# Two-level Winograd kernel: all-plus outer weight combinations built by accumulating DMAs, reordered outer products, and a scheduler that models DVE/GpSimd contention

A Trainium2 kernel in Tile, reviewed for correctness before it was run.

## The reference

~~~python
import numpy as np
import jax
import jax.numpy as jnp
def _softmax(x, axis=-1):
    return jax.nn.softmax(x, axis=axis)
def _gelu(x):
    return jax.nn.gelu(x, approximate=True)
def _silu(x):
    return jax.nn.silu(x)
def _sigmoid(x):
    return jax.nn.sigmoid(x)
def _layernorm(x, axis=-1, eps=1e-5):
    m = jnp.mean(x, axis=axis, keepdims=True)
    v = jnp.var(x, axis=axis, keepdims=True)
    return (x - m) / jnp.sqrt(v + eps)
def _scatter_add(tgt, idx, src, axis=0):
    return tgt.at[idx].add(src)
def _segment_sum(src, seg, n):
    return jax.ops.segment_sum(src, seg, n)
kernel_name = 'mk_rec_standalone_d1_rec_572006'
def setup_inputs(seed: int = 0):
    np.random.seed(seed)
    _w = jnp.asarray
    def _rec_inputs():
        import jax
        import jax.numpy as jnp
        _rk = jax.random.key(seed)
        r_x = -0.000520686 + 1.00062 * jax.random.normal(jax.random.fold_in(_rk, 1), (1024, 512), jnp.float32)
        return r_x
    r_x = _rec_inputs()
    def _L0_rec_setup():
        import jax, jax.numpy as jnp
        import numpy as np
        FEATURE_SIZE = 512
        MODEL_SIZE = 512
        EMBEDDING_SIZE = 64
        BATCH = 4096
        key = jax.random.key(seed)
        k_x, k_w, k_lw, k_lb = jax.random.split(key, 4)
        x = jax.random.normal(k_x, (BATCH, FEATURE_SIZE), dtype=jnp.float32)
        weight = jax.random.uniform(k_w, (EMBEDDING_SIZE, FEATURE_SIZE, MODEL_SIZE), dtype=jnp.float32)
        bound = 1.0 / np.sqrt(FEATURE_SIZE)
        lin_w = jax.random.uniform(k_lw, (MODEL_SIZE, FEATURE_SIZE), dtype=jnp.float32, minval=-bound, maxval=bound)
        lin_b = jax.random.uniform(k_lb, (MODEL_SIZE,), dtype=jnp.float32, minval=-bound, maxval=bound)
        return {'x': x, 'weight': weight, 'lin_w': lin_w, 'lin_b': lin_b}
    _L0_rec_all = _L0_rec_setup()
    _L0_rec_in = {k: v for k, v in _L0_rec_all.items() if k in ('weight', 'lin_w', 'lin_b', )}
    del _L0_rec_all
    return {
        "r_x": r_x,
        "L0_rec_weight": _L0_rec_in["weight"],
        "L0_rec_lin_w": _L0_rec_in["lin_w"],
        "L0_rec_lin_b": _L0_rec_in["lin_b"],
    }
def reference(r_x, L0_rec_weight, L0_rec_lin_w, L0_rec_lin_b):
    import jax
    import jax.numpy as jnp
    def _L0_rec_ref(x, weight, lin_w, lin_b):
        import jax, jax.numpy as jnp
        import numpy as np
        FEATURE_SIZE = 512
        MODEL_SIZE = 512
        EMBEDDING_SIZE = 64
        BATCH = 4096
        out_lin = x @ lin_w.T + lin_b
        xv = jnp.einsum('bf,efm->bem', x, weight)
        zp = jnp.einsum('bf,efm->bem', jnp.square(x), jnp.square(weight))
        interaction = 0.5 * jnp.sum(jnp.square(xv) - zp, axis=1)
        return out_lin + interaction
    y = _L0_rec_ref(r_x, L0_rec_weight, L0_rec_lin_w, L0_rec_lin_b)
    return y
~~~

## The kernel before

This version passed the check below.

~~~python
import heapq
from collections import defaultdict
from contextlib import ExitStack
from types import SimpleNamespace
import concourse.bass as bass
import concourse.tile as tile
from concourse import mybir
from concourse.bass import ts
from concourse._compat import with_exitstack
F32 = mybir.dt.float32
AF = mybir.ActivationFunctionType
ALU = mybir.AluOpType
AX = mybir.AxisListType
P = 128
G = 2
ORDER = (1, 6, 2, 7, 4, 5, 3)
SLOT = {1: 0, 7: 1, 2: 2, 4: 3, 5: 4, 6: 5, 3: 6}
PLACE = {5: -6, 3: -2, 1: 0, 6: 3, 2: 4, 7: 6, 4: 9}
PE, DVE, ACT, POOL, SP = "PE", "DVE", "ACT", "POOL", "SP"
class Plan:
    HOP = 0.12
    def __init__(self):
        self.ops = []
        self.writer = {}
        self.readers = defaultdict(list)
    def add(self, costs, emit, reads=(), writes=(), key=None, land=0.0):
        op = SimpleNamespace(
            n=len(self.ops), costs=costs, emit=emit, key=key, land=land,
            deps=set(), succ=[], latest=None, ready=0.0, end=None,
        )
        for r in reads:
            if r in self.writer:
                op.deps.add(self.writer[r])
        for w in writes:
            op.deps.update(self.readers[w])
            if w in self.writer:
                op.deps.add(self.writer[w])
        for r in reads:
            self.readers[r].append(op.n)
        for w in writes:
            self.writer[w], self.readers[w] = op.n, []
        op.deps.discard(op.n)
        self.ops.append(op)
    def order(self, spare=6.0):
        ops = self.ops
        chain = sorted((o for o in ops if o.key is not None), key=lambda o: o.key)
        t = 0.0
        for o in chain:
            o.latest = t
            t += o.costs[PE]
        for o in reversed(ops):
            for d in o.deps:
                ops[d].succ.append(o.n)
        waiting = [len(o.succ) for o in ops]
        stack = [o for o in ops if not o.succ]
        while stack:
            o = stack.pop()
            latest = t if o.latest is None else o.latest
            cost = min(o.costs.values()) + o.land + self.HOP
            for x in o.succ:
                latest = min(latest, ops[x].latest - cost)
            o.latest = latest
            for d in o.deps:
                waiting[d] -= 1
                if not waiting[d]:
                    stack.append(ops[d])
        left = [len(o.deps) for o in ops]
        pending = {e: set() for e in (PE, ACT, DVE, POOL, SP)}
        free = dict.fromkeys(pending, 0.0)
        times = [0.0]
        done, late, nxt = [], 0.0, 0
        def release(o):
            for e in o.costs:
                pending[e].add(o.n)
        for o in ops:
            if not left[o.n]:
                release(o)
        def pick(e, now):
            if e == PE:
                if nxt < len(chain):
                    o = chain[nxt]
                    if not left[o.n] and o.ready <= now:
                        return o
                return None
            for n in sorted((n for n in pending[e] if ops[n].ready <= now),
                            key=lambda n: (ops[n].latest, n)):
                o = ops[n]
                if len(o.costs) > 1 and e == DVE and o.latest + late - now > spare:
                    continue
                until = now + o.costs[e]
                if not any(
                    now < ops[u].ready < until - 0.2
                    and ops[u].latest < o.latest
                    and ops[u].latest + late < until + 0.1
                    for u in pending[e]
                ):
                    return o
            return None
        while len(done) < len(ops):
            now = heapq.heappop(times)
            moved = True
            while moved:
                moved = False
                for e in pending:
                    if free[e] > now:
                        continue
                    o = pick(e, now)
                    if o is None:
                        continue
                    moved = True
                    if e == PE:
                        nxt += 1
                        late = max(late, now - o.latest)
                    free[e] = now + o.costs[e]
                    heapq.heappush(times, free[e])
                    o.end = free[e] + o.land
                    for f in o.costs:
                        pending[f].discard(o.n)
                    done.append((o, e))
                    for x in o.succ:
                        left[x] -= 1
                        ops[x].ready = max(ops[x].ready, o.end + self.HOP)
                        if not left[x]:
                            release(ops[x])
                            heapq.heappush(times, ops[x].ready)
        return done
@with_exitstack
def kernel_body(
    ctx: ExitStack,
    tc: tile.TileContext,
    xT: bass.AP,
    weight: bass.AP,
    lin_wT: bass.AP,
    lin_b: bass.AP,
    out: bass.AP,
):
    nc = tc.nc
    NG, NQ, _, NCB, KH, N = weight.shape
    B = xT.shape[1]
    M = out.shape[1]
    NB = B // P
    NK = 2 * KH
    MG = M // NG
    MI = MG // 4
    E = N // MI
    H = B // 2
    Q = B // 4
    sb = ctx.enter_context(tc.tile_pool(name="sb", bufs=1))
    dram = ctx.enter_context(
        tc.tile_pool(name="dram", bufs=1, space=bass.MemoryType.DRAM)
    )
    ps = ctx.enter_context(
        tc.tile_pool(name="ps", bufs=1, space=bass.MemoryType.PSUM)
    )
    ctx.enter_context(tc.manual_schedule())
    buf = {}
    def make(name, shape, pool=sb):
        buf[name] = pool.tile(shape, F32, tag=name, name=name)
        return name
    def ring(tag, n, shape, pool=sb):
        names = [make(f"{tag}_{i}", shape, pool) for i in range(n)]
        state = [0]
        def take():
            state[0] += 1
            return names[(state[0] - 1) % n]
        return take
    half = [P, 2, N]
    for i in range(1, 8):
        make(f"X{i}", [P, 7, Q])
    for q in ("w11", "w12", "w21", "w22a", "w22b", "T1", "T2"):
        for c in range(NCB):
            make(f"{q}.{c}", half)
    for pos in range(4):
        make(f"oa{pos}", half)
        make(f"ob{pos}", half)
    t_ring = {k: ring(f"t{k}", 2, [P, N]) for k in range(1, 5)}
    p5_ring, p53_ring = ring("p5", 2, half), ring("p53", 3, half)
    c_ring, wsq_ring = ring("c", 3, half), ring("wsq", 2, half)
    make("b1", [P, G, N], ps)
    make("b3", [P, G, N], ps)
    b2_ring = ring("b2", 2, [P, G, N], ps)
    acc_ring = ring("acc", 2, [P, NB, MG])
    w2_sum = sb.tile([P, NK, M], F32, tag="w2_sum", name="w2_sum")
    bias = sb.tile([P, M], F32, tag="bias", name="bias_sb")
    acc_dram = dram.tile([P, NB, M], F32, tag="accd", name="accd")
    lin_dram = dram.tile([P, NB, M], F32, tag="lind", name="lind")
    plan = Plan()
    engines = {DVE: nc.vector, POOL: nc.gpsimd}
    PAIR = 1.72
    def two_input(o, a, b, sub, size=1024, psum=False):
        costs = {DVE: 0.15 + 1.09 * size / 1024}
        if not psum:
            costs[POOL] = 0.2 + 2.25 * size / 1024
        def emit(e):
            f = engines[e].tensor_sub if sub else engines[e].tensor_add
            f(o, a, b)
        return costs, emit
    def whole(o, a, b, sub=False, only=None, psum=False):
        costs, emit = two_input(buf[o], buf[a], buf[b], sub, psum=psum)
        plan.add({e: c for e, c in costs.items() if only in (None, e)}, emit, (a, b), (o,))
    def act(o, i, func, reads, writes, cost=1.04):
        def emit(_):
            if func is None:
                nc.scalar.copy(o, i)
            else:
                nc.scalar.activation(o, i, func)
        plan.add({ACT: cost}, emit, reads, writes)
    def reduce(o, i, reads, writes):
        plan.add(
            {DVE: 1.22},
            lambda _: nc.vector.tensor_reduce(
                o, i.rearrange("p a (m e) -> p a m e", e=E), axis=AX.X, op=ALU.add
            ),
            reads, writes,
        )
    def dma(o, i, reads, writes, cost=2.4, land=1.5, queue=nc.sync):
        plan.add({SP: cost}, lambda _: queue.dma_start(o, i), reads, writes, land=land)
    x_src = xT.rearrange("(p k) b -> p k b", k=NK)
    lw_src = lin_wT.rearrange("(p k) m -> p k m", k=NK)
    nc.gpsimd.dma_start(bias, lin_b.partition_broadcast(P))
    for k in range(NK):
        q, r = divmod(k, KH)
        for h in range(2):
            name = f"oa{2 * h + q}"
            dma(buf[name][:, r, :], x_src[:, k, ts(h, H)], (), ((name, r),),
                1.2, 2.0, nc.sync if h == 0 else nc.scalar)
        dma(buf[f"ob{q}"][:, r, :], lw_src[:, k, :], (), ((f"ob{q}", r),), 1.2, 2.0)
    lin_banks = ["b1", "b3", "b2_0", "b2_1"]
    for k in range(NK):
        q, r = divmod(k, KH)
        for g, bank in enumerate(lin_banks):
            h = g // 2
            def emit(_, k=k, q=q, r=r, g=g, h=h, bank=bank):
                for j in range(G):
                    nc.tensor.matmul(
                        buf[bank][:, j, :],
                        buf[f"oa{2 * h + q}"][:, r, ts((g * G + j) % (NB // 2), P)],
                        buf[f"ob{q}"][:, r, :],
                        start=(k == 0),
                        stop=(k == NK - 1),
                    )
            plan.add({PE: PAIR}, emit, ((f"oa{2 * h + q}", r), (f"ob{q}", r)),
                     (bank,), key=-1000 + 4 * k + g)
    for g, bank in enumerate(lin_banks):
        o = ("ob2", "ob3", "c_0", "c_1")[g]
        for j in range(G):
            costs, emit = two_input(buf[o][:, j, :], buf[bank][:, j, :], bias, False, 512, True)
            plan.add(costs, emit, (bank,), ((o, j),))
        dma(lin_dram[:, ts(g, G), :], buf[o], ((o, 0), (o, 1)), (o,))
    def block4(i):
        return buf[f"X{i}"][:, 0:4, :].rearrange("p (k q) b -> p k (q b)", k=2)
    a_buf = {"A11": "oa0", "A12": "oa1", "A21": "oa2", "A22": "oa3"}
    def a_parts(*names):
        return tuple((a_buf[n], r) for n in names if n in a_buf for r in range(KH)) + tuple(
            n for n in names if n not in a_buf
        )
    def a_ap(n):
        return buf[a_buf[n]] if n in a_buf else block4(int(n[1]))
    for i, n in ((1, "A11"), (2, "A12"), (4, "A22")):
        act(block4(i), a_ap(n), None, a_parts(n), (f"X{i}",))
    for i, a, b, sub in ((5, "A21", "A22", 0), (6, "X5", "A11", 1), (7, "A11", "A21", 1), (3, "A12", "X6", 1)):
        costs, emit = two_input(block4(i), a_ap(a), a_ap(b), sub)
        plan.add(costs, emit, a_parts(a, b), (f"X{i}",))
    for i in ORDER:
        x = buf[f"X{i}"]
        a11, a21, a12, a22 = (x[:, s, :] for s in range(4))
        s1, s2, s4 = (x[:, s, :] for s in range(4, 7))
        for o, a, b, sub in ((s1, a21, a22, 0), (s2, s1, a11, 1), (s4, a12, s2, 1), (a21, a11, a21, 1)):
            costs, emit = two_input(o, a, b, sub, 256)
            plan.add(costs, emit, (f"X{i}",), (f"X{i}",))
    for n in a_buf.values():
        plan.add({SP: 0.0}, None, (), (n,) + tuple((n, r) for r in range(KH)))
    for n in ("ob0", "ob1", "ob2", "ob3", "c_0", "c_1"):
        plan.add({SP: 0.0}, None, (), (n, (n, 0), (n, 1)))
    QUAD = ("w11", "w12", "w21", "w22")
    def w(g, q):
        return q + "ab"[g % 2] if q == "w22" else q
    def load(g):
        for q in (0, 1, 3, 2):
            for c in range(NCB):
                n = f"{w(g, QUAD[q])}.{c}"
                dma(buf[n], weight[g, q][:, c], (), (n,))
    def outer_sum(g, which):
        o, a, b = {
            1: ("T1", "w12", "w11"),
            2: ("T2", w(g, "w22"), "T1"),
            3: ("w12", w(g, "w22"), "w12"),
            4: ("w21", "w21", "T2"),
        }[which]
        for c in range(NCB):
            whole(f"{o}.{c}", f"{a}.{c}", f"{b}.{c}", True, DVE)
    def w_squares(g, q):
        row, col = divmod(QUAD.index(q), 2)
        for c in range(NCB):
            n, sq = f"{w(g, q)}.{c}", wsq_ring()
            act(buf[sq], buf[n], AF.Square, (n,), (sq,), 1.07)
            m = g * MG + (2 * col + c) * MI
            reduce(w2_sum[:, ts(row, KH), m:m + MI], buf[sq], (sq,), (("w2", row, m),))
    def finish(g, i, n, pos):
        row, col = {2: (0, 0), 3: (0, 1), 4: (1, 0), 5: (1, 1)}[i]
        q, cc = divmod(pos, 2)
        b, m = (row * 2 + q) * G, (col * 2 + cc) * MI
        act(buf[n], buf[n], AF.Square, (n,), (n,), 1.07)
        reduce(buf[acc_name[g]][:, b:b + G, m:m + MI], buf[n], (n,), ((acc_name[g], i, pos),))
    ADDEND = {6: "oa", 2: "oa", 7: "ob", 4: "oa", 3: "ob"}
    TARGET = {1: "oa", 6: "ob", 2: "oa", 7: "oa", 3: "ob"}
    RHS = {1: "w11", 2: "w21", 3: "w22", 4: "w21", 5: "T1", 6: "T2", 7: "w12"}
    acc_name = {}
    acc_parts = [(i, pos) for i in (2, 3, 4, 5) for pos in range(4)]
    def tree(s, g, i):
        r = [f"{w(g, RHS[i])}.{c}" for c in range(NCB)]
        b11, b21, b12, b22 = (buf[r[c]][:, k, :] for c in range(NCB) for k in range(KH))
        t = {k: t_ring[k]() for k in range(1, 5)}
        for k, a, b, reads in (
            (1, b12, b11, (r[0], r[1])),
            (2, b22, buf[t[1]], (r[1], t[1])),
            (3, b22, b12, (r[1],)),
            (4, b21, buf[t[2]], (r[0], t[2])),
        ):
            costs, emit = two_input(buf[t[k]], a, b, True, 512)
            plan.add({POOL: costs[POOL]}, emit, reads, (t[k],))
        rhs = {
            1: (b11, r[0]), 2: (b21, r[0]), 3: (b22, r[1]), 4: (buf[t[4]], t[4]),
            5: (buf[t[1]], t[1]), 6: (buf[t[2]], t[2]), 7: (buf[t[3]], t[3]),
        }
        def product(p, b, first):
            op, name = rhs[p]
            def emit(_):
                for j in range(G):
                    nc.tensor.matmul(
                        buf[b][:, j, :], buf[f"X{i}"][:, SLOT[p], ts(j, P)], op,
                        start=first, stop=True, skip_group_check=True,
                    )
            plan.add({PE: PAIR}, emit, (name, f"X{i}", b), (b,), key=7 * s + PLACE[p])
        def copy(o, b):
            act(buf[o], buf[b], None, (b,), (o,))
        def target(pos):
            return f"{TARGET[i]}{pos}" if i in TARGET else c_ring()
        def outer_psum(b, pos):
            if i == 1:
                copy(f"oa{pos}", b)
            elif i == 5:
                for n in (f"oa{pos}", f"ob{pos}"):
                    whole(n, n, b, psum=True)
                finish(g, i, f"oa{pos}", pos)
            else:
                o = target(pos)
                whole(o, b, f"{ADDEND[i]}{pos}", psum=True)
                if i in (2, 4, 3):
                    finish(g, i, o, pos)
        def outer_sbuf(b, p, pos):
            if i == 1:
                whole(f"oa{pos}", b, p, psum=True)
            elif i == 5:
                whole(p, b, p, psum=True)
                for n in (f"oa{pos}", f"ob{pos}"):
                    whole(n, n, p)
                finish(g, i, f"oa{pos}", pos)
            else:
                a, o = f"{ADDEND[i]}{pos}", target(pos)
                z = p if o == a else o
                whole(z, b, p, psum=True)
                whole(o, z, a)
                if i in (2, 4, 3):
                    finish(g, i, o, pos)
        b2, p5, p53 = b2_ring(), p5_ring(), p53_ring()
        product(5, "b3", True)
        copy(p5, "b3")
        product(3, "b3", False)
        copy(p53, "b3")
        product(1, "b1", True)
        copy(b2, "b1")
        product(6, b2, False)
        outer_sbuf(b2, p53, 1)
        product(2, "b1", False)
        outer_psum("b1", 0)
        product(7, b2, False)
        outer_sbuf(b2, p5, 3)
        product(4, b2, False)
        outer_psum(b2, 2)
    for g in range(NG):
        acc_name[g] = acc_ring()
        load(g)
        outer_sum(g, 1)
        outer_sum(g, 2)
        w_squares(g, "w12")
        for idx, i in enumerate(ORDER):
            if i == 1:
                w_squares(g, "w11")
            if i == 2:
                w_squares(g, "w21")
            if i == 7:
                outer_sum(g, 3)
            if i == 4:
                outer_sum(g, 4)
            if i == 5:
                w_squares(g, "w22")
            tree(7 * g + idx, g, i)
        if g + 1 < NG:
            names = tuple((acc_name[g], *k) for k in acc_parts)
            dma(acc_dram[:, :, ts(g, MG)], buf[acc_name[g]], names, names + (("accd", g),))
    xe = {(h, q): (f"w11.{q}", f"w12.{q}")[h] for h in range(2) for q in range(2)}
    last = acc_name[NG - 1]
    edge = M - MG
    acc_all = ("T2.0", "T2.1", w(NG, "w22") + ".0", w(NG, "w22") + ".1")
    lin_all = ("w21.0", "w21.1", "T1.0", "T1.1")
    for (h, q), n in xe.items():
        dma(buf[n], x_src[:, ts(q, KH), ts(h, H)], (), (n,))
    for g in range(NB // G):
        n, a = lin_all[g], acc_all[g]
        dma(buf[a][:, :, 0:edge], acc_dram[:, ts(g, G), 0:edge],
            tuple(("accd", x) for x in range(NG - 1)), (a,))
        dma(buf[n], lin_dram[:, ts(g, G), :], (), (n,))
    for n in xe.values():
        plan.add(
            {DVE: 1.24},
            lambda _, x=buf[n]: nc.vector.scalar_tensor_tensor(
                x, x, -0.5, x, ALU.mult, ALU.mult
            ),
            (n,), (n,),
        )
    def add_acc(g, lo, hi, a, reads):
        l = buf[lin_all[g]][:, :, lo:hi]
        plan.add(
            {DVE: 0.15 + 1.09 * (hi - lo) / N},
            lambda _: nc.vector.scalar_tensor_tensor(l, a, 0.5, l, ALU.mult, ALU.add),
            reads + (lin_all[g],), (lin_all[g],),
        )
    for g in range(NB // G):
        add_acc(g, 0, edge, buf[acc_all[g]][:, :, 0:edge], (acc_all[g],))
    for g in range(NB // G):
        rows = {0: (2, 3), 1: (4, 5)}[g // 2]
        reads = tuple((last, i, 2 * (g % 2) + c) for i in rows for c in range(2))
        add_acc(g, edge, M, buf[last][:, ts(g, G), :], reads)
    out_dst = out.rearrange("(n p) m -> p n m", p=P)
    w2_parts = tuple(("w2", row, m * MI) for row in range(2) for m in range(M // MI))
    for g, bank in enumerate(("b3", "b1", "b2_0", "b2_1")):
        o = acc_all[g]
        h = g // 2
        for j in range(G):
            def emit(_, bank=bank, g=g, h=h, j=j):
                for k in range(NK):
                    nc.tensor.matmul(
                        buf[bank][:, j, :],
                        buf[xe[h, k // KH]][:, k % KH, ts((g * G + j) % (NB // 2), P)],
                        w2_sum[:, k, :],
                        start=(k == 0), stop=(k == NK - 1),
                    )
            plan.add({PE: 2 * PAIR}, emit, (xe[h, 0], xe[h, 1]) + w2_parts,
                     ((bank, j),) + ((bank,) if j == 0 else ()), key=1e6 + 2 * g + j)
            costs, emit = two_input(
                buf[o][:, j, :], buf[bank][:, j, :], buf[lin_all[g]][:, j, :], False, 512, True
            )
            plan.add(costs, emit, ((bank, j), lin_all[g], o), ((o, "out", j),))
            dma(out_dst[:, g * G + j, :], buf[o][:, j, :], ((o, "out", j),), ())
    for op, engine in plan.order():
        if op.emit:
            op.emit(engine)
def kernel(r_x, L0_rec_weight, L0_rec_lin_w, L0_rec_lin_b):
    import numpy as np
    import concourse.bacc as bacc
    from concourse.bass_utils import run_bass_kernel_spmd
    w = np.asarray(L0_rec_weight)
    n_e, n_f, n_m = w.shape
    p, n_k, width = 128, n_f // 128, 512
    m_in = width // n_e
    groups = n_m // (4 * m_in)
    w = w.reshape(n_e, p, 2, n_k // 2, groups, 2, 2, m_in).transpose(4, 2, 5, 1, 6, 3, 7, 0)
    arrays = {
        "xT": np.ascontiguousarray(np.asarray(r_x).T),
        "weight": np.ascontiguousarray(w).reshape(groups, 4, p, 2, n_k // 2, width),
        "lin_wT": np.ascontiguousarray(np.asarray(L0_rec_lin_w).T),
        "lin_b": np.ascontiguousarray(L0_rec_lin_b),
    }
    nc = bacc.Bacc("TRN2", target_bir_lowering=False, num_devices=1)
    args = [
        nc.dram_tensor(n, a.shape, F32, kind="ExternalInput").ap()
        for n, a in arrays.items()
    ]
    shape = (arrays["xT"].shape[1], arrays["lin_wT"].shape[1])
    args.append(nc.dram_tensor("out", shape, F32, kind="ExternalOutput").ap())
    with tile.TileContext(nc) as tc:
        kernel_body(tc, *args)
    r = run_bass_kernel_spmd(nc, [arrays], core_ids=[0])
    return r.results[0]["out"]
~~~

## The change

The change takes the outer weight combinations off VectorE by loading and summing them with accumulating GpSimd DMAs. DMAs can only add here, so the outer Winograd step is rewritten with all-plus weight sums and re-signed x combinations; any sign flip in an output block disappears when the block is squared. Outer product 5 moves ahead of 4, so the addend for position 3 can be folded into the PSUM evacuation of inner product 5 and one full-width ScalarE copy is saved. The list scheduler gets new cost constants and lengthens DVE and GpSimd operations that overlap.

~~~diff
--- before.py
+++ after.py
@@ -12,22 +12,22 @@
 ALU = mybir.AluOpType
 AX = mybir.AxisListType
 P = 128
 G = 2
-ORDER = (1, 6, 2, 7, 4, 5, 3)
+ORDER = (1, 6, 2, 7, 5, 4, 3)
 SLOT = {1: 0, 7: 1, 2: 2, 4: 3, 5: 4, 6: 5, 3: 6}
 PLACE = {5: -6, 3: -2, 1: 0, 6: 3, 2: 4, 7: 6, 4: 9}
 PE, DVE, ACT, POOL, SP = "PE", "DVE", "ACT", "POOL", "SP"
 class Plan:
-    HOP = 0.12
+    HOP = 0.18
     def __init__(self):
         self.ops = []
         self.writer = {}
         self.readers = defaultdict(list)
-    def add(self, costs, emit, reads=(), writes=(), key=None, land=0.0):
+    def add(self, costs, emit, reads=(), writes=(), key=None, land=0.0, both=False):
         op = SimpleNamespace(
             n=len(self.ops), costs=costs, emit=emit, key=key, land=land,
-            deps=set(), succ=[], latest=None, ready=0.0, end=None,
+            deps=set(), succ=[], latest=None, end=None, both=both,
         )
         for r in reads:
             if r in self.writer:
                 op.deps.add(self.writer[r])
@@ -40,9 +40,9 @@
         for w in writes:
             self.writer[w], self.readers[w] = op.n, []
         op.deps.discard(op.n)
         self.ops.append(op)
-    def order(self, spare=6.0):
+    def order(self, spare=4.0):
         ops = self.ops
         chain = sorted((o for o in ops if o.key is not None), key=lambda o: o.key)
         t = 0.0
         for o in chain:
@@ -66,34 +66,43 @@
                     stack.append(ops[d])
         left = [len(o.deps) for o in ops]
         pending = {e: set() for e in (PE, ACT, DVE, POOL, SP)}
         free = dict.fromkeys(pending, 0.0)
-        times = [0.0]
+        running = dict.fromkeys(pending)
+        times = [self.HOP]
         done, late, nxt = [], 0.0, 0
         def release(o):
             for e in o.costs:
                 pending[e].add(o.n)
+        def ready(o):
+            return max([0.0] + [ops[d].end for d in o.deps]) + self.HOP
+        def longer(e, by):
+            free[e] += by
+            running[e].end += by
+            heapq.heappush(times, free[e])
+            heapq.heappush(times, running[e].end + self.HOP)
         for o in ops:
             if not left[o.n]:
                 release(o)
         def pick(e, now):
             if e == PE:
                 if nxt < len(chain):
                     o = chain[nxt]
-                    if not left[o.n] and o.ready <= now:
+                    if not left[o.n] and ready(o) <= now + 1e-6:
                         return o
                 return None
-            for n in sorted((n for n in pending[e] if ops[n].ready <= now),
+            at = {n: ready(ops[n]) for n in pending[e]}
+            for n in sorted((n for n in at if at[n] <= now + 1e-6),
                             key=lambda n: (ops[n].latest, n)):
                 o = ops[n]
                 if len(o.costs) > 1 and e == DVE and o.latest + late - now > spare:
                     continue
                 until = now + o.costs[e]
                 if not any(
-                    now < ops[u].ready < until - 0.2
+                    now + 1e-6 < at[u] < until - 0.2
                     and ops[u].latest < o.latest
                     and ops[u].latest + late < until + 0.1
-                    for u in pending[e]
+                    for u in at
                 ):
                     return o
             return None
         while len(done) < len(ops):
@@ -101,29 +110,38 @@
             moved = True
             while moved:
                 moved = False
                 for e in pending:
-                    if free[e] > now:
+                    if free[e] > now + 1e-6:
                         continue
                     o = pick(e, now)
                     if o is None:
                         continue
                     moved = True
                     if e == PE:
                         nxt += 1
                         late = max(late, now - o.latest)
-                    free[e] = now + o.costs[e]
+                    cost = o.costs[e]
+                    if e == DVE and o.both and free[POOL] > now + 0.1:
+                        over = free[POOL] - now
+                        cost += 0.9 * over
+                        longer(POOL, 0.35 * over)
+                    elif e == POOL and free[DVE] > now + 0.1 and running[DVE].both:
+                        over = free[DVE] - now
+                        cost += 0.5 * over
+                        longer(DVE, 0.9 * over)
+                    free[e] = now + cost
+                    running[e] = o
+                    o.end = free[e] + o.land
                     heapq.heappush(times, free[e])
-                    o.end = free[e] + o.land
+                    heapq.heappush(times, o.end + self.HOP)
                     for f in o.costs:
                         pending[f].discard(o.n)
                     done.append((o, e))
                     for x in o.succ:
                         left[x] -= 1
-                        ops[x].ready = max(ops[x].ready, o.end + self.HOP)
                         if not left[x]:
                             release(ops[x])
-                            heapq.heappush(times, ops[x].ready)
         return done
 @with_exitstack
 def kernel_body(
     ctx: ExitStack,
@@ -167,10 +185,9 @@
     half = [P, 2, N]
     for i in range(1, 8):
         make(f"X{i}", [P, 7, Q])
     for q in ("w11", "w12", "w21", "w22a", "w22b", "T1", "T2"):
-        for c in range(NCB):
-            make(f"{q}.{c}", half)
+        make(q, [P, 2, 2, N])
     for pos in range(4):
         make(f"oa{pos}", half)
         make(f"ob{pos}", half)
     t_ring = {k: ring(f"t{k}", 2, [P, N]) for k in range(1, 5)}
@@ -187,18 +204,19 @@
     plan = Plan()
     engines = {DVE: nc.vector, POOL: nc.gpsimd}
     PAIR = 1.72
     def two_input(o, a, b, sub, size=1024, psum=False):
-        costs = {DVE: 0.15 + 1.09 * size / 1024}
+        costs = {DVE: 0.08 + 1.06 * size / 1024}
         if not psum:
-            costs[POOL] = 0.2 + 2.25 * size / 1024
+            costs[POOL] = 0.14 + 2.19 * size / 1024
         def emit(e):
             f = engines[e].tensor_sub if sub else engines[e].tensor_add
             f(o, a, b)
         return costs, emit
     def whole(o, a, b, sub=False, only=None, psum=False):
         costs, emit = two_input(buf[o], buf[a], buf[b], sub, psum=psum)
-        plan.add({e: c for e, c in costs.items() if only in (None, e)}, emit, (a, b), (o,))
+        plan.add({e: c for e, c in costs.items() if only in (None, e)}, emit, (a, b), (o,),
+                 both=not psum)
     def act(o, i, func, reads, writes, cost=1.04):
         def emit(_):
             if func is None:
                 nc.scalar.copy(o, i)
@@ -206,9 +224,9 @@
                 nc.scalar.activation(o, i, func)
         plan.add({ACT: cost}, emit, reads, writes)
     def reduce(o, i, reads, writes):
         plan.add(
-            {DVE: 1.22},
+            {DVE: 1.14},
             lambda _: nc.vector.tensor_reduce(
                 o, i.rearrange("p a (m e) -> p a m e", e=E), axis=AX.X, op=ALU.add
             ),
             reads, writes,
@@ -257,44 +275,65 @@
     def a_ap(n):
         return buf[a_buf[n]] if n in a_buf else block4(int(n[1]))
     for i, n in ((1, "A11"), (2, "A12"), (4, "A22")):
         act(block4(i), a_ap(n), None, a_parts(n), (f"X{i}",))
-    for i, a, b, sub in ((5, "A21", "A22", 0), (6, "X5", "A11", 1), (7, "A11", "A21", 1), (3, "A12", "X6", 1)):
-        costs, emit = two_input(block4(i), a_ap(a), a_ap(b), sub)
-        plan.add(costs, emit, a_parts(a, b), (f"X{i}",))
+    def x_sum(i, o, a, b, kind, reads, size):
+        if kind != "-a - b":
+            costs, emit = two_input(o, a, b, kind == "a - b", size)
+        else:
+            costs = {DVE: two_input(o, a, b, True, size)[0][DVE]}
+            def emit(_):
+                nc.vector.scalar_tensor_tensor(o, a, -1.0, b, ALU.mult, ALU.subtract)
+        plan.add(costs, emit, reads, (f"X{i}",), both=True)
+    for i, a, b, kind in (
+        (5, "A22", "A21", "a - b"),
+        (6, "X5", "A11", "-a - b"),
+        (7, "A11", "A21", "a - b"),
+        (3, "X6", "A12", "-a - b"),
+    ):
+        x_sum(i, block4(i), a_ap(a), a_ap(b), kind, a_parts(a, b), 1024)
     for i in ORDER:
         x = buf[f"X{i}"]
         a11, a21, a12, a22 = (x[:, s, :] for s in range(4))
         s1, s2, s4 = (x[:, s, :] for s in range(4, 7))
-        for o, a, b, sub in ((s1, a21, a22, 0), (s2, s1, a11, 1), (s4, a12, s2, 1), (a21, a11, a21, 1)):
-            costs, emit = two_input(o, a, b, sub, 256)
-            plan.add(costs, emit, (f"X{i}",), (f"X{i}",))
+        for o, a, b, kind in (
+            (s1, a21, a22, "a + b"),
+            (s2, s1, a11, "a - b"),
+            (s4, a12, s2, "a - b"),
+            (a21, a11, a21, "a - b"),
+        ):
+            x_sum(i, o, a, b, kind, (f"X{i}",), 256)
     for n in a_buf.values():
         plan.add({SP: 0.0}, None, (), (n,) + tuple((n, r) for r in range(KH)))
     for n in ("ob0", "ob1", "ob2", "ob3", "c_0", "c_1"):
         plan.add({SP: 0.0}, None, (), (n, (n, 0), (n, 1)))
     QUAD = ("w11", "w12", "w21", "w22")
     def w(g, q):
         return q + "ab"[g % 2] if q == "w22" else q
-    def load(g):
-        for q in (0, 1, 3, 2):
-            for c in range(NCB):
-                n = f"{w(g, QUAD[q])}.{c}"
-                dma(buf[n], weight[g, q][:, c], (), (n,))
+    def load(g, q):
+        n = w(g, QUAD[q])
+        dma(buf[n], weight[g, q], (), (n,), 4.8)
+    def load_more(n, src, reads=()):
+        plan.add(
+            {POOL: 1.0},
+            lambda _: nc.gpsimd.dma_start(buf[n], src, accum_op=ALU.add),
+            (n,) + reads, (n,), land=8.0,
+        )
     def outer_sum(g, which):
-        o, a, b = {
-            1: ("T1", "w12", "w11"),
-            2: ("T2", w(g, "w22"), "T1"),
-            3: ("w12", w(g, "w22"), "w12"),
-            4: ("w21", "w21", "T2"),
-        }[which]
-        for c in range(NCB):
-            whole(f"{o}.{c}", f"{a}.{c}", f"{b}.{c}", True, DVE)
+        if which < 3:
+            n = f"T{which}"
+            dma(buf[n], weight[g, 0], (), (n,), 4.8)
+            for q in (1, 3)[:which]:
+                load_more(n, weight[g, q])
+        elif which == 3:
+            load_more("w12", weight[g, 3])
+        else:
+            load_more("w21", buf["T2"], ("T2",))
     def w_squares(g, q):
         row, col = divmod(QUAD.index(q), 2)
         for c in range(NCB):
-            n, sq = f"{w(g, q)}.{c}", wsq_ring()
-            act(buf[sq], buf[n], AF.Square, (n,), (sq,), 1.07)
+            n, sq = w(g, q), wsq_ring()
+            act(buf[sq], buf[n][:, c], AF.Square, (n,), (sq,), 1.07)
             m = g * MG + (2 * col + c) * MI
             reduce(w2_sum[:, ts(row, KH), m:m + MI], buf[sq], (sq,), (("w2", row, m),))
     def finish(g, i, n, pos):
         row, col = {2: (0, 0), 3: (0, 1), 4: (1, 0), 5: (1, 1)}[i]
@@ -302,26 +341,26 @@
         b, m = (row * 2 + q) * G, (col * 2 + cc) * MI
         act(buf[n], buf[n], AF.Square, (n,), (n,), 1.07)
         reduce(buf[acc_name[g]][:, b:b + G, m:m + MI], buf[n], (n,), ((acc_name[g], i, pos),))
     ADDEND = {6: "oa", 2: "oa", 7: "ob", 4: "oa", 3: "ob"}
-    TARGET = {1: "oa", 6: "ob", 2: "oa", 7: "oa", 3: "ob"}
+    TARGET = {1: "oa", 6: "ob", 2: "oa", 7: "oa", 4: "oa", 3: "ob"}
     RHS = {1: "w11", 2: "w21", 3: "w22", 4: "w21", 5: "T1", 6: "T2", 7: "w12"}
     acc_name = {}
     acc_parts = [(i, pos) for i in (2, 3, 4, 5) for pos in range(4)]
     def tree(s, g, i):
-        r = [f"{w(g, RHS[i])}.{c}" for c in range(NCB)]
-        b11, b21, b12, b22 = (buf[r[c]][:, k, :] for c in range(NCB) for k in range(KH))
+        r = w(g, RHS[i])
+        b11, b21, b12, b22 = (buf[r][:, c, k, :] for c in range(NCB) for k in range(KH))
         t = {k: t_ring[k]() for k in range(1, 5)}
         for k, a, b, reads in (
-            (1, b12, b11, (r[0], r[1])),
-            (2, b22, buf[t[1]], (r[1], t[1])),
-            (3, b22, b12, (r[1],)),
-            (4, b21, buf[t[2]], (r[0], t[2])),
+            (1, b12, b11, (r,)),
+            (2, b22, buf[t[1]], (r, t[1])),
+            (3, b22, b12, (r,)),
+            (4, b21, buf[t[2]], (r, t[2])),
         ):
             costs, emit = two_input(buf[t[k]], a, b, True, 512)
             plan.add({POOL: costs[POOL]}, emit, reads, (t[k],))
         rhs = {
-            1: (b11, r[0]), 2: (b21, r[0]), 3: (b22, r[1]), 4: (buf[t[4]], t[4]),
+            1: (b11, r), 2: (b21, r), 3: (b22, r), 4: (buf[t[4]], t[4]),
             5: (buf[t[1]], t[1]), 6: (buf[t[2]], t[2]), 7: (buf[t[3]], t[3]),
         }
         def product(p, b, first):
             op, name = rhs[p]
@@ -334,16 +373,19 @@
             plan.add({PE: PAIR}, emit, (name, f"X{i}", b), (b,), key=7 * s + PLACE[p])
         def copy(o, b):
             act(buf[o], buf[b], None, (b,), (o,))
         def target(pos):
-            return f"{TARGET[i]}{pos}" if i in TARGET else c_ring()
+            return f"{TARGET[i]}{pos}"
+        def early(pos):
+            return pos == 3 and i in (2, 7, 4, 3)
         def outer_psum(b, pos):
             if i == 1:
                 copy(f"oa{pos}", b)
             elif i == 5:
-                for n in (f"oa{pos}", f"ob{pos}"):
-                    whole(n, n, b, psum=True)
-                finish(g, i, f"oa{pos}", pos)
+                o = c_ring()
+                whole(o, f"oa{pos}", b, psum=True)
+                whole(f"ob{pos}", f"ob{pos}", b, psum=True)
+                finish(g, i, o, pos)
             else:
                 o = target(pos)
                 whole(o, b, f"{ADDEND[i]}{pos}", psum=True)
                 if i in (2, 4, 3):
@@ -351,22 +393,29 @@
         def outer_sbuf(b, p, pos):
             if i == 1:
                 whole(f"oa{pos}", b, p, psum=True)
             elif i == 5:
+                o = c_ring()
                 whole(p, b, p, psum=True)
-                for n in (f"oa{pos}", f"ob{pos}"):
-                    whole(n, n, p)
-                finish(g, i, f"oa{pos}", pos)
+                whole(o, f"oa{pos}", p)
+                whole(f"ob{pos}", f"ob{pos}", p)
+                finish(g, i, o, pos)
             else:
                 a, o = f"{ADDEND[i]}{pos}", target(pos)
-                z = p if o == a else o
-                whole(z, b, p, psum=True)
-                whole(o, z, a)
+                if early(pos):
+                    whole(o, b, p, psum=True)
+                else:
+                    z = p if o == a else o
+                    whole(z, b, p, psum=True)
+                    whole(o, z, a)
                 if i in (2, 4, 3):
                     finish(g, i, o, pos)
         b2, p5, p53 = b2_ring(), p5_ring(), p53_ring()
         product(5, "b3", True)
-        copy(p5, "b3")
+        if early(3):
+            whole(p5, "b3", f"{ADDEND[i]}3", psum=True)
+        else:
+            copy(p5, "b3")
         product(3, "b3", False)
         copy(p53, "b3")
         product(1, "b1", True)
         copy(b2, "b1")
@@ -379,11 +428,13 @@
         product(4, b2, False)
         outer_psum(b2, 2)
     for g in range(NG):
         acc_name[g] = acc_ring()
-        load(g)
+        load(g, 0)
+        outer_sum(g, 2)
+        for q in (1, 2, 3):
+            load(g, q)
         outer_sum(g, 1)
-        outer_sum(g, 2)
         w_squares(g, "w12")
         for idx, i in enumerate(ORDER):
             if i == 1:
                 w_squares(g, "w11")
@@ -398,13 +449,17 @@
             tree(7 * g + idx, g, i)
         if g + 1 < NG:
             names = tuple((acc_name[g], *k) for k in acc_parts)
             dma(acc_dram[:, :, ts(g, MG)], buf[acc_name[g]], names, names + (("accd", g),))
-    xe = {(h, q): (f"w11.{q}", f"w12.{q}")[h] for h in range(2) for q in range(2)}
+    for n in ("w11", "w12", "w21", "T1", "T2", w(NG, "w22")):
+        for c in range(2):
+            buf[n, c] = buf[n][:, c]
+        plan.add({SP: 0.0}, None, (), (n, (n, 0), (n, 1)))
+    xe = {(h, q): (("w11", "w12")[h], q) for h in range(2) for q in range(2)}
     last = acc_name[NG - 1]
     edge = M - MG
-    acc_all = ("T2.0", "T2.1", w(NG, "w22") + ".0", w(NG, "w22") + ".1")
-    lin_all = ("w21.0", "w21.1", "T1.0", "T1.1")
+    acc_all = tuple((n, c) for n in ("T2", w(NG, "w22")) for c in range(2))
+    lin_all = tuple((n, c) for n in ("w21", "T1") for c in range(2))
     for (h, q), n in xe.items():
         dma(buf[n], x_src[:, ts(q, KH), ts(h, H)], (), (n,))
     for g in range(NB // G):
         n, a = lin_all[g], acc_all[g]
~~~

## The check

The check is the build for the chip, then a run in the instruction-level simulator with its race detector on. The run must end, and the outputs must be finite and agree with the reference within bounds. The ways it can end:

A. it passes
B. a data race: two accesses to the same memory (SBUF, PSUM or DRAM) that nothing orders, a PSUM bank conflict among them
C. a semaphore race: a wait that different increments can meet, or an increment or clear that is not ordered with a wait and can change what the wait sees
D. deadlock or hang: instructions wait on each other for ever, whether the build finds the cycle, the simulator stops, or the run times out
E. NaN or inf turns up in an output or on the way
F. wrong values: finite, but they differ from the reference by more than the check allows
G. a read of memory that was never written or still holds another tile's data, or an access out of bounds
H. the build refuses the kernel: no space, an operand or instruction that the hardware rules do not allow, or a check of the builder such as low-precision accumulation
I. the chip stops the program with an error

## The review, before the run

**Outer algebra.** `outer_sum` now gives T1 = B11+B12, T2 = B11+B12+B22, w12 = B12+B22 and w21 = B21+T2. This is Winograd on A·D and D·B·D with D = diag(1,-1).
- The scheme then needs S1 = A21-A22 against -T1, which equals (A22-A21)·T1. That matches `(5, "A22", "A21", "a - b")`.
- S2 = A21-A22-A11 = -X5-A11, and S4 = -A12-S2 = -X6-A12. Both match the "-a - b" rows, and `scalar_tensor_tensor(o, a, -1.0, b, mult, subtract)` computes exactly that.
- P2 and P4 carry two minus signs each, so X2 and X4 stay plain copies.
- The result is C·D. C12 and C22 are negated, and `finish` squares them.
- The inner level keeps its original signs.

**Accumulation order 1,6,2,7,5,4,3.** oa=P1; ob=U2; oa=C11 is finished; oa=U3. Tree 5 writes U3+P5 into a `c` buffer and updates ob to U4, leaving oa intact. Tree 4 makes oa=U3+P4, and tree 3 makes ob=U4+P3. All correct. The four `c` uses on a ring of three are ordered by name in `Plan`.

**In-order PE chain.** This is the first deadlock suspicion. With `early(3)`, product 3 of tree s (key 7s-2) waits for `whole(p5, "b3", ADDEND3)`.
- An addend written by tree s-1 would need that tree's product 7, key 7s-1, and the chain would jam.
- The actual writers are tree 1 for 2, 6 for 7, 7 for 4 and 5 for 3. Each is tree s-2, whose product 7 has key 7s-8.
- Tree 6, whose addend comes from the tree directly before it, is excluded from `early`.
- The two-deep p5 ring also looks back to s-2.

**Scheduler.** Each start pushes `free[e]` and `o.end + HOP`, and `longer` pushes both again. A running operation's successors cannot have started, because their ready time lies beyond `now`. `running` is set whenever `free` exceeds `now`. Emission remains a topological order, so in-order engines do not wait in a cycle.

**Weight buffers.**
- T2 is written in full by the SP DMA before two accumulates; each `load_more` both reads and writes `n`.
- w12 and w21 are squared before they are altered. Tree 2 uses raw w21 before `outer_sum(g, 4)`.
- The next T2 load waits for `load_more("w21", buf["T2"], ("T2",))` through its read.

**DMA accumulate.** This deserves the least trust.
- The Trainium skill page "DMA: Bandwidth & Descriptors" says accumulate belongs to GpSimd's queue, that same-queue DMAs are not ordered, and that an accumulate needs the earlier completion semaphore.
- All accesses are to tracked tiles, so the write-after-write pairs on T2, and the SP-to-GpSimd pair, should receive semaphore waits.
- Each partition moves 2·2·512 = 2048 fp32, exactly the element count that page gives as the limit. Both sides are fp32, shaped [128,2,2,512]. No destination element is named twice.

**PSUM.** b1, b3 and two b2 tiles still use eight banks. The lin matmuls set the written bits that `product(6, b2, False)` needs over the ACT copy. Every DVE add has at most one PSUM input, the new p5 add included.

**Shapes and tail.** `buf[r][:, c, k, :]` keeps the old b11, b21, b12, b22 order. SBUF bytes are unchanged. The marker `plan.add({SP: 0.0}, None, (), (n, (n, 0), (n, 1)))` carries whole-buffer dependencies to the halves. w(16,"w22") is w22a, idle since group 14. The tuple keys match their later uses.

**Numerics.** Positive T sums raise intermediate magnitudes a few times. Everything stays fp32 against outputs in the thousands, so the extra error is around 1e-5 relative or less.

Chances: A 0.81, B 0.05, C 0.01, D 0.03, E 0.01, F 0.03, G 0.01, H 0.04, I 0.01.

Forecast: A

## The result

The version passed the check. It also gave the right result on a Trainium2 chip.

## Why

**Signs in the outer step.** An accumulating DMA can only add here, so T1, T2, w12 and w21 became plain sums. Negating the off-diagonal blocks of B and the second block column of A gives the old scheme these sums, with minus signs to place on the x side.
- S1 against T1 needs `(5, "A22", "A21", "a - b")`.
- S2 needs `(6, "X5", "A11", "-a - b")` and S4 needs `(3, "X6", "A12", "-a - b")`.
- X7 is unchanged. The two minus signs in products 2 and 4 cancel, so X2 and X4 stay copies.
- C12 and C22 come out negated, and `finish` squares every block before reducing it.

Leaving X5 as A21 + A22 would have given finite wrong values (not run).

**Order 1,6,2,7,5,4,3.** Tree 7 leaves U3 in oa, and tree 4 needs U3 after tree 5. The old tree 5 wrote U3+P5 over oa and squared it there. The new one takes `o = c_ring()` and, of oa and ob, changes only ob. Changing `ORDER` alone would have fed tree 4 squared data (not run). The added entry `4: "oa"` in `TARGET` is the matching half.

**The early addend and the PE chain.** Product 3 of tree s has key 7s-2 and rewrites b3, so it waits for `whole(p5, "b3", f"{ADDEND[i]}3", psum=True)`. That add also waits for the last writer of its addend at position 3.
- For trees 2, 7, 4 and 3 the writer is tree 1, 6, 7 or 5, each two places back. Its product 7 has key 7(s-2)+6 = 7s-8, ahead of both products on b3.
- Had the writer been one place back, its product 7 would have key 7s-1, behind product 3 at 7s-2. The PE chain would wait on its own later entry.
- Tree 6 is in that position, and `i in (2, 7, 4, 3)` leaves it out. In the old order, trees 4 and 3 were in it too, so the swap of 5 and 4 is a condition of the saving in those two trees.
- A slip here would stop `order()` itself: the list of times would empty before all operations were placed (not run).

**Accumulating DMAs.** In `load_more`, `(n,) + reads, (n,)` makes each accumulate both reader and writer of its target. T2 is therefore loaded, then increased by quadrant 1, then by quadrant 3.
- `load_more("w21", buf["T2"], ("T2",))` holds the next group's T2 load back.
- Squares of w12 and w21 are planned before the accumulates that change them.
- `Plan` fixes the order of emission, and Tile puts waits on the tracked tiles. A forgotten source read in `Plan`, such as that of T2, would more likely give a wrong order, hence wrong values, than an unordered pair (not run).

**Scheduler.** `ready` is now computed from the current ends. `longer` moves `running[e].end` and pushes both new times. A successor of a running operation cannot have been placed, because its ready time lies after `now`. The cost constants can change the order but cannot break a dependency.

**PSUM.** The four tiles of two banks and the start flags on the products are as before. The new p5 add has one PSUM operand, b3, and one SBUF operand.

**Not settled.** No run with a part left out is shown, so no single guard is proven necessary. No timing is shown, and neither the error margin nor the accuracy of the DVE/GpSimd contention model can be read from the result.

## On a chip

The race check reported no unordered accumulate, and on a chip that order matters: the Trainium skill page "DMA: Bandwidth & Descriptors" says that one queue does not order two DMAs and that an accumulate holds nothing between its read and its write. Here the Trainium2 run gave the right result, which supports the ordering for that run. Whether the change is faster rests on nothing shown.

## The review in hindsight

The forecast was right. The deciding step was the check of the PE chain: "The actual writers are tree 1 for 2, 6 for 7, 7 for 4 and 5 for 3. Each is tree s-2, whose product 7 has key 7s-8." It closed the likeliest hang with key numbers and explained why tree 6 is excluded. The second was following oa and ob through the new order and seeing that tree 5 leaves oa intact.

The sign derivation was done block by block and is correct. The accumulating DMAs were rightly named as the place of least trust. For them the review rested on "All accesses are to tracked tiles", and the passed race check and the chip run are consistent with it.

One weak spot: "outputs in the thousands" and "around 1e-5 relative or less" are estimates that no run shown confirms. The conclusion on numerics held, but its size was not established.

## What to carry to other kernels

When products are reordered in a scheme that reuses accumulators, follow each accumulator through the new order and check that no step overwrites a value a later step still needs. When an addend is folded into an earlier evacuation, compare the position in the matmul order of the product that makes the addend with that of the product that waits for the evacuation. An accumulating DMA must be treated as a read and a write of its destination and must wait for earlier DMAs that write those bytes to complete, because sharing a queue does not order it after an earlier DMA's write.
